# A change to a kernel

A Trainium2 kernel in raw Bass. Each change is traced through the code before it is run; then its result is given, and at the end why.

## The inputs

From the reference program:

~~~python
kernel_name = 'mk_dlrm_tower_d1_rec_r8_e1ff2c'
~~~

The reference program's inputs, by name, type and shape:

~~~text
r_bottom_mlp_out: float32 [512, 128]
ids: int32 [512, 27]
tbl_0: float32 [125000, 128]
tbl_1: float32 [12500, 128]
tbl_2: float32 [1000, 128]
tbl_3: float32 [1000, 128]
tbl_4: float32 [1250, 128]
tbl_5: float32 [1250, 128]
tbl_6: float32 [12500, 128]
tbl_7: float32 [12500, 128]
tbl_8: float32 [1250, 128]
tbl_9: float32 [12500, 128]
tbl_10: float32 [1000, 128]
tbl_11: float32 [1000, 128]
tbl_12: float32 [1000, 128]
tbl_13: float32 [12500, 128]
tbl_14: float32 [1000, 128]
tbl_15: float32 [1000, 128]
tbl_16: float32 [1250, 128]
tbl_17: float32 [1000, 128]
tbl_18: float32 [12500, 128]
tbl_19: float32 [1250, 128]
tbl_20: float32 [1000, 128]
tbl_21: float32 [1000, 128]
tbl_22: float32 [1250, 128]
tbl_23: float32 [12500, 128]
tbl_24: float32 [12500, 128]
tbl_25: float32 [1000, 128]
tbl_26: float32 [1000, 128]
W_top1: float32 [607, 512]
b_top1: float32 [512]
W_top2: float32 [512, 256]
b_top2: float32 [256]
W_top3: float32 [256, 1]
~~~

## The kernel

This version passes the check below.

~~~python
from contextlib import ExitStack
from itertools import combinations
import concourse.bass as bass
from concourse import mybir
F32 = mybir.dt.float32
F16 = mybir.dt.float16
F32R = mybir.dt.float32r
I32 = mybir.dt.int32
ALU = mybir.AluOpType
ACT = mybir.ActivationFunctionType
P = 128
QUAD = 32
PER_GRAM = P // QUAD
N_ONE_HOT = 9
PART_FROM = 3
WARM_UP = (20, 14)
TABLE_RING = 5
TABLE_K = 8
ACT_BLOCK = TABLE_K - 1
ONE_HOT_ROWS = 2048
def plan_tables(vocab):
    least = min(vocab)
    small = [f for f in range(len(vocab)) if vocab[f] == least and least % TABLE_K == 0 and least < ONE_HOT_ROWS]
    def runs_without(one_hot):
        runs = []
        for f in range(len(vocab)):
            if f in one_hot:
                continue
            if runs and runs[-1][-1] == f - 1 and len(runs[-1]) < 4:
                runs[-1].append(f)
            else:
                runs.append([f])
        return runs
    choices = [(*(f for f in fs if f != part), part) for fs in combinations(small, N_ONE_HOT) for part in fs]
    one_hot = min(choices, key=lambda fs: len(runs_without(fs)) + len(runs_without(fs[:-1])))
    return one_hot, runs_without(one_hot[:-1]), runs_without(one_hot)
def dlrm_tower_kernel(nc, bottom, ids, tables, w1, b1, w2, b2, w3, out):
    B, FEAT = ids.shape
    D = bottom.shape[1]
    N1, N2 = w1.shape[1], w2.shape[1]
    CHUNKS = B // P
    COLS = FEAT - 1
    TILES = -(-COLS // PER_GRAM)
    STAGED = TILES // 2
    LONG = COLS % PER_GRAM or PER_GRAM
    FIRST_TILE = [int(r >= LONG) for r in range(PER_GRAM)]
    FREE_ROW = STAGED * PER_GRAM + STAGED * PER_GRAM - LONG
    FREE = QUAD - FREE_ROW
    def place(f):
        t, r = divmod(f - 1, PER_GRAM)
        return r, FIRST_TILE[r] + t
    for f in range(1, FEAT):
        if place(f)[1] < STAGED:
            assert f <= FREE and f + STAGED * PER_GRAM <= FREE_ROW
    assert 2 * STAGED < TILES and COLS < QUAD
    GROUPS = P // PER_GRAM
    GSTEP = 128
    PER_UNIT = 8
    UNITS = GROUPS // PER_UNIT
    GRAM_ROWS = P - QUAD + COLS
    K1 = N1 // P
    PAIR_ROWS = FEAT * (FEAT - 1) // 2
    BANK = 512
    one_hot, *early_late = plan_tables([t.shape[0] for t in tables])
    runs = [early_late[c >= PART_FROM] for c in range(CHUNKS)]
    LAST = CHUNKS - 1
    *most, end_run = runs[LAST]
    runs[LAST] = [*most, end_run[:-1], end_run[-1:]]
    RUNS = [len(runs[c]) for c in range(CHUNKS)]
    LATE_RUNS = [2 * (c == LAST) for c in range(CHUNKS)]
    EARLY_RUNS = min(N_ONE_HOT - 1, RUNS[0])
    slot = {f: i for i, f in enumerate(f for run in runs[0] for f in run)}
    TBL_ROWS = tables[one_hot[0]].shape[0]
    TP = TBL_ROWS // TABLE_K
    TP16 = TP // 16 * 16
    BIAS_ROW = P - 1
    def chunks_of(n):
        return range(PART_FROM if n == N_ONE_HOT - 1 else 0, CHUNKS)
    def samples_of(n):
        return slice(chunks_of(n)[0] * P, B)
    pt_order = [("ids", 0), ("ids", 1)]
    for n in range(N_ONE_HOT):
        pt_order += [("ids", n + 2)] * (n + 2 < N_ONE_HOT) + [(0, n - 1)] * (0 < n <= EARLY_RUNS)
    pt_order += [(c, i) for c in range(CHUNKS) for i in range(RUNS[c]) if (c, i) >= (0, EARLY_RUNS)]
    with ExitStack() as ctx:
        def sb(name, shape, dt=F32):
            return ctx.enter_context(nc.sbuf_tensor(name, shape, dt))
        def ps(name, shape):
            return ctx.enter_context(nc.psum_tensor(name, shape, F32))
        def sem(name):
            return ctx.enter_context(nc.semaphore(name))
        ids_sb = sb("ids_sb", [P, CHUNKS * FEAT], I32)
        ids_h = sb("ids_h", [P, N_ONE_HOT, CHUNKS], F16)
        ids_b = sb("ids_b", [P, 2, B])
        row_i = sb("row_i", [P, TABLE_K], I32)
        row_f = sb("row_f", [P, TABLE_K])
        tbl = sb("tbl", [P, TABLE_RING, TABLE_K, D])
        high = sb("high", [P, 2, TABLE_K, D], F32R)
        low = sb("low", [P, 2, TABLE_K, D], F32R)
        hot = sb("hot", [P, 2, TABLE_K, B], F32R)
        away = sb("away", [P, B])
        rows = sb("rows", [P, 2, len(slot), D])
        ET = sb("ET", [P, CHUNKS, P, QUAD])
        Z = sb("Z", [P, 2, TILES, P])
        W1Z = sb("W1Z", [P, TILES - STAGED, N1])
        W1A = sb("W1A", [P, N1])
        W1B = sb("W1B", [P, N1])
        W1AB = sb("W1AB", [P, N1])
        W2S = sb("W2S", [P, K1, N2])
        W3S = sb("W3S", [P, N2])
        b2_sb = sb("b2_sb", [P, N2])
        ident = sb("ident", [P, P])
        ident_h = sb("ident_h", [P, P], F16)
        ones = sb("ones", [1, P])
        warm = sb("warm", [P, P], F16)
        bot = sb("bot", [P, CHUNKS, D])
        botT = sb("botT", [P, CHUNKS, P])
        H1T = sb("H1T", [P, K1, P])
        H2 = sb("H2", [P, N2])
        prod = sb("prod", [P, N2])
        y = sb("y", [P, CHUNKS])
        pT = [ps(f"pT{i}", [P, BANK]) for i in range(2)]
        pG = [ps(f"pG{i}", [P, PER_UNIT * GSTEP]) for i in range(2)]
        pH = ps("pH", [P, K1 * P])
        pF = ps("pF", [P, N2])
        spare_use = (LAST, RUNS[LAST] - 2)
        pH_last = pT[pt_order.index(spare_use) % 2]
        ids_in = sem("ids_in")
        tbl_in = [sem(f"tbl_in_{n}") for n in range(N_ONE_HOT)]
        bot_in = sem("bot_in")
        w1ab_in = sem("w1ab_in")
        weights_in = sem("weights_in")
        w1z_in = sem("w1z_in")
        rows_in = [[sem(f"rows_in_{c}_{i}") for i in range(RUNS[c])] for c in range(CHUNKS)]
        ident_zero = sem("ident_zero")
        ident_done = sem("ident_done")
        ident_h_done = sem("ident_h_done")
        row_i_done = sem("row_i_done")
        row_f_done = sem("row_f_done")
        ids_h_done = sem("ids_h_done")
        ids_spread = sem("ids_spread")
        ids_b_done = sem("ids_b_done")
        high_done = sem("high_done")
        low_done = sem("low_done")
        hot_done = sem("hot_done")
        away_done = sem("away_done")
        hot_act_done = sem("hot_act_done")
        looked_up = sem("looked_up")
        lookup_moved = sem("lookup_moved")
        pads_done = sem("pads_done")
        w1z_zeroed = sem("w1z_zeroed")
        w1ab_done = sem("w1ab_done")
        bot_transposed = sem("bot_transposed")
        bot_moved = sem("bot_moved")
        transposed = sem("transposed")
        et_act = sem("et_act")
        et_dve = sem("et_dve")
        grams = sem("grams")
        z_act = sem("z_act")
        z_dve = sem("z_dve")
        packed_long = sem("packed_long")
        packed_short = sem("packed_short")
        packed_pool = sem("packed_pool")
        warm_done = sem("warm_done")
        dense1 = sem("dense1")
        z_zeroed = sem("z_zeroed")
        ones_done = sem("ones_done")
        h1_done = sem("h1_done")
        dense2 = sem("dense2")
        h2_done = sem("h2_done")
        y_done = sem("y_done")
        out_done = sem("out_done")
        block = ctx.enter_context(nc.Block())
        def mover(i):
            return (et_dve, et_act)[i % 2]
        def moved_until(c, i):
            return sum(len(range(i % 2, RUNS[b], 2)) for b in range(c)) + i // 2 + 1
        def transposed_until(c, i):
            return sum(RUNS[:c]) + i + 1
        def pack(eng, c, r):
            return eng.dma_start(Z[QUAD * r + FREE_ROW:QUAD * (r + 1), c % 2, STAGED + FIRST_TILE[r]:2 * STAGED, :],
                                 Z[QUAD * r:QUAD * r + FREE, c % 2, FIRST_TILE[r]:STAGED, :])
        @block.sync
        def _(sp):
            sp.dma_start(ids_sb[:, :], ids.rearrange("(p c) f -> p (c f)", c=CHUNKS)).then_inc(ids_in, 16)
            for n, f in enumerate(one_hot):
                if n >= TABLE_RING:
                    sp.wait_ge(low_done, n - TABLE_RING + 1)
                t = tables[f].rearrange("(p k) d -> p k d", k=TABLE_K)
                sp.dma_start(tbl[0:TP16, n % TABLE_RING, :, :], t[0:TP16, :, :]).then_inc(tbl_in[n], 16)
                sp.dma_start(tbl[TP16:TP, n % TABLE_RING, :, :], t[TP16:TP, :, :]).then_inc(tbl_in[n], 16)
                if n == 1:
                    sp.dma_start(bot[:, :, :], bottom.rearrange("(p c) d -> p c d", c=CHUNKS)).then_inc(bot_in, 16)
            sp.dma_start(W1A[:, :], w1[0:D, :]).then_inc(w1ab_in, 16)
            sp.dma_start(W1B[:, :], w1[D + PAIR_ROWS:D + PAIR_ROWS + D, :]).then_inc(w1ab_in, 16)
            sp.wait_ge(w1z_zeroed, TILES - STAGED)
            for f in range(1, FEAT):
                r, t = place(f)
                to, row = (t, QUAD * r + FREE_ROW) if t < STAGED else (t - STAGED, QUAD * r)
                at = D + f * (f - 1) // 2
                sp.dma_start(W1Z[row:row + f, to, :], w1[at:at + f, :]).then_inc(w1z_in, 16)
            sp.dma_start(W1Z[BIAS_ROW:BIAS_ROW + 1, TILES - 1 - STAGED, :], b1.rearrange("(a n) -> a n", a=1)).then_inc(w1z_in, 16)
            sp.dma_start(b2_sb[:, :], b2.rearrange("(a n) -> a n", a=1).to_broadcast([P, N2])).then_inc(weights_in, 16)
            sp.dma_start(W2S[:, :, :], w2.rearrange("(k p) n -> p k n", p=P)).then_inc(weights_in, 16)
            sp.dma_start(W3S[:, :], w3.rearrange("n a -> a n").to_broadcast([P, N2])).then_inc(weights_in, 16)
            for c in range(CHUNKS):
                sp.wait_ge(z_dve, (c + 1) * UNITS)
                sp.wait_ge(z_act, (c + 1) * UNITS)
                for r in range(PER_GRAM - (c == LAST)):
                    pack(sp, c, r).then_inc(packed_long if r < LONG else packed_short, 16)
            sp.wait_ge(y_done, CHUNKS)
            sp.dma_start(out.rearrange("(p c) a -> p (c a)", c=CHUNKS), y[:, :]).then_inc(out_done, 16)
            sp.wait_ge(out_done, 16)
        @block.gpsimd
        def _(pool):
            pool.wait_ge(ident_zero, 1)
            pool.affine_select(out=ident[:, :], in_=ident[:, :], compare_op=ALU.not_equal, fill=1.0,
                               base=0, pattern=[[-1, P]], channel_multiplier=1).then_inc(ident_done, 1)
            pool.iota(row_i[:, :], pattern=[[1, TABLE_K]], base=0, channel_multiplier=TABLE_K).then_inc(row_i_done, 1)
            pool.wait_ge(ids_in, 16)
            for c in range(CHUNKS):
                for i, run in enumerate(runs[c]):
                    if c >= 2:
                        pool.wait_ge(transposed, transposed_until(c - 2, max(
                            j for j, before in enumerate(runs[c - 2]) if set(before) & set(run))))
                    for f in run:
                        pool.indirect_dma_start(
                            out=rows[:, c % 2, slot[f], :], out_offset=None, in_=tables[f][:, :],
                            in_offset=bass.IndirectOffsetOnAxis(ap=ids_sb[:, c * FEAT + f:c * FEAT + f + 1], axis=0),
                        ).then_inc(rows_in[c][i], 16)
            pool.wait_ge(z_dve, CHUNKS * UNITS)
            pool.wait_ge(z_act, CHUNKS * UNITS)
            pack(pool, LAST, PER_GRAM - 1).then_inc(packed_pool, 16)
        def move_run(engine_copy, eng, c, i):
            eng.wait_ge(transposed, transposed_until(c, i))
            f0, n = runs[c][i][0], len(runs[c][i])
            engine_copy(ET[:, c, :, f0:f0 + n].rearrange("d p f -> d f p"),
                        pT[pt_order.index((c, i)) % 2][:, 0:n * P].rearrange("d (f p) -> d f p", p=P)
                        ).then_inc(mover(i), 1)
        def move_gram(engine_copy, eng, c, u, half, moved):
            eng.wait_ge(grams, c * UNITS + u + 1)
            if c >= 2 and u == 0:
                eng.wait_ge(dense1, c - 1)
            src = pG[(c * UNITS + u) % 2][:, :].rearrange("m (j n) -> m j n", n=GSTEP)
            at = u * PER_UNIT * PER_GRAM
            for s in (2 * half, 2 * half + 1):
                for r in range(PER_GRAM):
                    n = len(range(r, COLS, PER_GRAM))
                    last = engine_copy(
                        Z[QUAD * r:QUAD * r + COLS, c % 2, FIRST_TILE[r]:FIRST_TILE[r] + n, at + s:at + PER_UNIT * PER_GRAM:PER_GRAM],
                        src[QUAD * s:QUAD * s + COLS, :, COLS * s + r:COLS * s + COLS:PER_GRAM].rearrange("m j t -> m t j"))
            last.then_inc(moved, 1)
        @block.scalar
        def _(act):
            def ids_and_high(n):
                act.wait_ge(ids_spread, n + 1)
                if n >= 2:
                    act.wait_ge(hot_done, (n - 1) * ACT_BLOCK)
                nc.scalar.copy(ids_b[:, n % 2, samples_of(n)],
                               pT[pt_order.index(("ids", n)) % 2][:, samples_of(n)]).then_inc(ids_b_done, 1)
                act.wait_ge(tbl_in[n], 32)
                if n >= 2:
                    act.wait_ge(looked_up, n - 1)
                nc.scalar.copy(high[0:TP, n % 2, :, :], tbl[0:TP, n % TABLE_RING, :, :]).then_inc(high_done, 1)
            def one_hot_block(n):
                act.wait_ge(ids_b_done, n + 1)
                if n:
                    act.wait_ge(hot_act_done, n)
                else:
                    act.wait_ge(row_f_done, 1)
                nc.scalar.activation(away[0:TP, samples_of(n)], ids_b[0:TP, n % 2, samples_of(n)], ACT.Abs, scale=-1.0,
                                     bias=row_f[0:TP, ACT_BLOCK:ACT_BLOCK + 1]).then_inc(away_done, 1)
                act.wait_ge(away_done, n + 1)
                if n >= 2:
                    act.wait_ge(looked_up, n - 1)
                nc.scalar.activation(hot[0:TP, n % 2, ACT_BLOCK, samples_of(n)], away[0:TP, samples_of(n)],
                                     ACT.Relu, scale=-1.0, bias=1.0).then_inc(hot_act_done, 1)
            def move_lookup(n):
                act.wait_ge(looked_up, n + 1)
                nc.scalar.copy(ET[:, chunks_of(n)[0]:CHUNKS, :, one_hot[n]].rearrange("d c p -> d (c p)"),
                               pG[n % 2][:, samples_of(n)]).then_inc(lookup_moved, 1)
            def zero_pads(c):
                nc.scalar.memzero(ET[:, c, :, FEAT:QUAD]).then_inc(pads_done, 1)
            ids_and_high(0)
            one_hot_block(0)
            for n in range(N_ONE_HOT):
                if n + 1 < N_ONE_HOT:
                    ids_and_high(n + 1)
                    one_hot_block(n + 1)
                if n:
                    move_lookup(n - 1)
                if n >= 2 and (n - 2) % 2 == 1 and n - 2 < EARLY_RUNS:
                    move_run(nc.scalar.copy, act, 0, n - 2)
                for t in range(2 * n, min(2 * n + 2, TILES - STAGED)):
                    nc.scalar.memzero(W1Z[:, t, :]).then_inc(w1z_zeroed, 1)
                if n == 3:
                    zero_pads(0)
            move_lookup(N_ONE_HOT - 1)
            def relu_h1(c):
                act.wait_ge(dense1, c + 1)
                half = K1 // 2
                for k in (0, half):
                    src = pH[:, k * P:(k + half) * P]
                    if c == LAST and k == half:
                        act.wait_ge(dense1, c + 2)
                        src = pH_last[:, 0:half * P]
                    nc.scalar.activation(H1T[:, k:k + half, :].rearrange("n k p -> n (k p)"),
                                         src, ACT.Relu).then_inc(h1_done, 1)
            def runs_of(c, first, end):
                for i in range(first, end):
                    if i % 2 == 1:
                        move_run(nc.scalar.copy, act, c, i)
            runs_of(0, max(N_ONE_HOT - 2, 0), RUNS[0])
            for c in range(CHUNKS):
                if c == 0:
                    act.wait_ge(z_zeroed, 1)
                    act.wait_ge(ones_done, 1)
                for u in range(UNITS):
                    move_gram(nc.scalar.copy, act, c, u, 1, z_act)
                if c + 1 < CHUNKS:
                    zero_pads(c + 1)
                before = RUNS[c + 1] - LATE_RUNS[c + 1] if c < LAST else 0
                runs_of(c + 1, 0, before)
                relu_h1(c)
                if c < LAST:
                    runs_of(c + 1, before, RUNS[c + 1])
        @block.vector
        def _(dve):
            nc.vector.memset(ident[:, :], 0.0).then_inc(ident_zero, 1)
            nc.vector.memset(warm[:, :], 0.0).then_inc(warm_done, 1)
            nc.vector.memset(Z[:, :, :, :], 0.0).then_inc(z_zeroed, 1)
            dve.wait_ge(ident_done, 1)
            nc.vector.tensor_copy(ident_h[:, :], ident[:, :]).then_inc(ident_h_done, 1)
            dve.wait_ge(row_i_done, 1)
            nc.vector.tensor_copy(row_f[:, :], row_i[:, :]).then_inc(row_f_done, 1)
            dve.wait_ge(ids_in, 16)
            ids_cf = ids_sb[:, :].rearrange("p (c f) -> p c f", f=FEAT)
            for n, f in enumerate(one_hot):
                nc.vector.tensor_copy(ids_h[:, n, :], ids_cf[:, :, f]).then_inc(ids_h_done, 1)
            dve.wait_ge(z_zeroed, 1)
            nc.vector.memset(Z[P - QUAD:P, :, TILES - 1, :], 1.0).then_inc(ones_done, 1)
            nc.vector.memset(ones[:, :], 1.0).then_inc(ones_done, 1)
            dve.wait_ge(row_f_done, 1)
            for n in range(N_ONE_HOT):
                dve.wait_ge(ids_b_done, n + 1)
                if n >= 2:
                    dve.wait_ge(looked_up, n - 1)
                for k in range(ACT_BLOCK):
                    if k == TABLE_K // 2:
                        dve.wait_ge(high_done, n + 1)
                        nc.vector.tensor_tensor(low[0:TP, n % 2, :, :], tbl[0:TP, n % TABLE_RING, :, :],
                                                high[0:TP, n % 2, :, :], ALU.subtract).then_inc(low_done, 1)
                    nc.vector.tensor_scalar(hot[0:TP, n % 2, k, samples_of(n)], ids_b[0:TP, n % 2, samples_of(n)],
                                            row_f[0:TP, k:k + 1], None, ALU.is_equal).then_inc(hot_done, 1)
                if n >= 2 and (n - 2) % 2 == 0 and n - 2 < EARLY_RUNS:
                    move_run(nc.vector.tensor_copy, dve, 0, n - 2)
            def dense3(c):
                dve.wait_ge(dense2, c + 1)
                if c == 0:
                    dve.wait_ge(weights_in, 3 * 16)
                if c:
                    dve.wait_ge(y_done, c)
                h2 = pF
                if c < LAST:
                    nc.vector.tensor_tensor(H2[:, :], pF[:, :], b2_sb[:, :], ALU.add).then_inc(h2_done, 1)
                    dve.wait_ge(h2_done, c + 1)
                    h2 = H2
                nc.vector.scalar_tensor_tensor(out=prod[:, :], in0=h2[:, :], scalar=0.0, in1=W3S[:, :],
                                               op0=ALU.max, op1=ALU.mult, accum_out=y[:, c:c + 1]).then_inc(y_done, 1)
            def runs_of(c, first, end):
                for i in range(first, end):
                    if i % 2 == 0:
                        move_run(nc.vector.tensor_copy, dve, c, i)
            runs_of(0, max(N_ONE_HOT - 2, 0), RUNS[0])
            dve.wait_ge(bot_transposed, 1)
            nc.vector.tensor_copy(botT[:, :, :].rearrange("d c p -> d (c p)"), pH[:, :]).then_inc(bot_moved, 1)
            dve.wait_ge(w1ab_in, 32)
            nc.vector.tensor_tensor(W1AB[:, :], W1A[:, :], W1B[:, :], ALU.add).then_inc(w1ab_done, 1)
            for c in range(CHUNKS):
                for u in range(UNITS):
                    move_gram(nc.vector.tensor_copy, dve, c, u, 0, z_dve)
                if c:
                    dense3(c - 1)
                if c + 1 < CHUNKS:
                    runs_of(c + 1, 0, RUNS[c + 1])
            dense3(CHUNKS - 1)
        @block.tensor
        def _(pe):
            def free_pt(use):
                k = pt_order.index(use)
                if k >= 2:
                    before = pt_order[k - 2]
                    if before[0] == "ids":
                        pe.wait_ge(ids_b_done, before[1] + 1)
                    else:
                        pe.wait_ge(mover(before[1]), moved_until(*before))
                return pT[k % 2]
            def spread_ids(n):
                pe.wait_ge(ids_h_done, n + 1)
                bank = free_pt(("ids", n))
                for c in chunks_of(n):
                    last = nc.tensor.matmul(bank[:, c * P:(c + 1) * P], ids_h[:, n, c:c + 1].to_broadcast([P, P]),
                                            ident_h[:, :], start=True, stop=True)
                last.then_inc(ids_spread, 1)
            def transpose_run(c, i):
                pe.wait_ge(rows_in[c][i], 16 * len(runs[c][i]))
                bank = free_pt((c, i))
                for x, f in enumerate(runs[c][i]):
                    last = nc.tensor.transpose(bank[:, x * P:(x + 1) * P], rows[:, c % 2, slot[f], :], ident[:, :])
                last.then_inc(transposed, 1)
            def dense_layer2(c):
                if 0 < c < LAST:
                    pe.wait_ge(h2_done, c)
                for k in range(K1):
                    if k % (K1 // 2) == 0:
                        pe.wait_ge(h1_done, 2 * c + k // (K1 // 2) + 1)
                    last = nc.tensor.matmul(pF[:, :], H1T[:, k, :], W2S[:, k, :],
                                            start=k == 0 and c < LAST, stop=k == K1 - 1)
                last.then_inc(dense2, 1)
            pe.wait_ge(warm_done, 1)
            for x in range(sum(WARM_UP)):
                if x == WARM_UP[0]:
                    pe.wait_ge(ident_h_done, 1)
                    spread_ids(0)
                    spread_ids(1)
                nc.tensor.matmul(pF[:, 0:P], warm[:, :], warm[:, :], start=True, stop=True)
            for n in range(N_ONE_HOT):
                if n == 1:
                    pe.wait_ge(bot_in, 16)
                    for c in range(CHUNKS):
                        last = nc.tensor.transpose(pH[:, c * P:(c + 1) * P], bot[:, c, :], ident[:, :])
                    last.then_inc(bot_transposed, 1)
                if n >= 2:
                    pe.wait_ge(lookup_moved, n - 1)
                half = TABLE_K // 2
                first, second = range(half), range(half, TABLE_K)
                for x, (part, blocks) in enumerate(((high, first), (low, first), (high, second), (low, second))):
                    if x < 2:
                        pe.wait_ge((high_done, low_done)[x], n + 1)
                    for k in blocks:
                        if part is high and k < ACT_BLOCK:
                            pe.wait_ge(hot_done, n * ACT_BLOCK + k + 1)
                        elif part is high:
                            pe.wait_ge(hot_act_done, n + 1)
                        last = nc.tensor.matmul(pG[n % 2][:, samples_of(n)], part[0:TP, n % 2, k, :],
                                                hot[0:TP, n % 2, k, samples_of(n)],
                                                start=x == 0 and k == 0, stop=x == 3 and k == TABLE_K - 1)
                last.then_inc(looked_up, 1)
                if n + 2 < N_ONE_HOT:
                    spread_ids(n + 2)
                if 0 < n <= EARLY_RUNS:
                    transpose_run(0, n - 1)
            for i in range(EARLY_RUNS, RUNS[0]):
                transpose_run(0, i)
            def dense_layer1(c, weights, acts, units=range(K1), first=False, last=False):
                for k in units:
                    bank, at, clears = pH, k, k == 0
                    if c == LAST and k >= K1 // 2:
                        bank, at, clears = pH_last, k - K1 // 2, k == K1 // 2
                    done = nc.tensor.matmul(bank[:, at * P:(at + 1) * P], weights[:, k * P:(k + 1) * P], acts,
                                            start=first and clears, stop=last, skip_group_check=True)
                return done
            def dense_layer1_bottom(c, units=range(K1)):
                if c:
                    pe.wait_ge(h1_done, 2 * c)
                else:
                    pe.wait_ge(bot_moved, 1)
                    pe.wait_ge(w1ab_done, 1)
                if c == LAST and K1 - 1 in units:
                    pe.wait_ge(mover(spare_use[1]), moved_until(*spare_use))
                dense_layer1(c, W1AB, botT[:, c, :], units, first=True)
            for c in range(CHUNKS):
                if c == CHUNKS - 1:
                    dense_layer1_bottom(c, range(K1 // 2))
                pe.wait_ge(pads_done, c + 1)
                for i in range(max(RUNS[c] - 2, 0), RUNS[c]):
                    pe.wait_ge(mover(i), moved_until(c, i))
                for u in range(UNITS):
                    k = c * UNITS + u
                    if k < 2 and c < PART_FROM:
                        pe.wait_ge(lookup_moved, N_ONE_HOT - (k % 2 != (N_ONE_HOT - 1) % 2))
                    elif k == 0:
                        pe.wait_ge(lookup_moved, N_ONE_HOT)
                    if k >= 2:
                        pe.wait_ge(z_dve, k - 1)
                        pe.wait_ge(z_act, k - 1)
                    for j in range(PER_UNIT):
                        s0 = PER_GRAM * (u * PER_UNIT + j)
                        four = ET[:, c, s0:s0 + PER_GRAM, :]
                        last = nc.tensor.matmul(pG[k % 2][0:GRAM_ROWS, j * GSTEP:j * GSTEP + PER_GRAM * COLS],
                                                four.rearrange("d s f -> d (s f)")[:, 0:GRAM_ROWS], four[:, :, 1:FEAT],
                                                start=True, stop=True)
                    last.then_inc(grams, 1)
                early = list(range(RUNS[c + 1] - LATE_RUNS[c + 1])) if c < LAST else []
                def next_run():
                    if early:
                        transpose_run(c + 1, early.pop(0))
                next_run()
                if c:
                    dense_layer2(c - 1)
                if c + 1 < LAST:
                    next_run()
                dense_layer1_bottom(c, range(K1 // 2, K1) if c == LAST else range(K1))
                next_run()
                if c == 0:
                    pe.wait_ge(weights_in, 3 * 16)
                    pe.wait_ge(ones_done, 1)
                    pe.wait_ge(w1z_in, 16 * (COLS + 1))
                pe.wait_ge(z_dve, (c + 1) * UNITS)
                pe.wait_ge(z_act, (c + 1) * UNITS)
                def pairs(t, units=range(K1), last=False):
                    return dense_layer1(c, W1Z[:, t - STAGED, :], Z[:, c % 2, t, :], units, last=last)
                for t in range(2 * STAGED, TILES):
                    pairs(t)
                    next_run()
                if c == 0:
                    next_run()
                if c == LAST:
                    pe.wait_ge(ones_done, 2)
                    pe.wait_ge(h2_done, c)
                    nc.tensor.matmul(pF[:, :], ones[0:1, :], b2_sb[0:1, :], start=True, stop=False)
                pe.wait_ge(packed_long, 16 * LONG * (c + 1))
                pairs(STAGED)
                next_run()
                pe.wait_ge(packed_short, 16 * ((PER_GRAM - LONG) * (c + 1) - (c == LAST)))
                if c == LAST:
                    pe.wait_ge(packed_pool, 16)
                end_tiles = range(STAGED + 1, 2 * STAGED)
                for units in ((range(K1 // 2), range(K1 // 2, K1)) if c == LAST else (range(K1),)):
                    for t in end_tiles:
                        done = pairs(t, units, last=t == end_tiles[-1])
                        if t != end_tiles[-1]:
                            next_run()
                    done.then_inc(dense1, 1)
                if c < LAST:
                    for i in range(RUNS[c + 1] - LATE_RUNS[c + 1], RUNS[c + 1]):
                        transpose_run(c + 1, i)
            dense_layer2(LAST)
def kernel(**inputs):
    import numpy as np
    import concourse.bacc as bacc
    from concourse.bass_utils import run_bass_kernel_spmd
    n_tables = sum(name.startswith("tbl_") for name in inputs)
    names = ["r_bottom_mlp_out", "ids"] + [f"tbl_{i}" for i in range(n_tables)] + ["W_top1", "b_top1", "W_top2", "b_top2", "W_top3"]
    nc = bacc.Bacc("TRN2", target_bir_lowering=False, num_devices=1)
    arrays, aps = {}, {}
    for name in names:
        a = np.ascontiguousarray(inputs[name])
        arrays[f"in_{name}"] = a
        aps[name] = nc.dram_tensor(f"in_{name}", a.shape, mybir.dt.from_np(a.dtype), kind="ExternalInput").ap()
    out = nc.dram_tensor("out_y", (inputs["ids"].shape[0], 1), F32, kind="ExternalOutput").ap()
    dlrm_tower_kernel(nc, aps["r_bottom_mlp_out"], aps["ids"], [aps[f"tbl_{i}"] for i in range(n_tables)],
                      aps["W_top1"], aps["b_top1"], aps["W_top2"], aps["b_top2"], aps["W_top3"], out)
    r = run_bass_kernel_spmd(nc, [arrays], core_ids=[0])
    return r.results[0]["out_y"]
~~~

## The check

Each version is built for the chip and then run in the instruction-level simulator with its race detector on. The run must end, and the outputs must be finite and agree with the reference within bounds. A version can fail by a data race, a semaphore race, a deadlock, NaN or inf, wrong values, a read of memory that it has not written, or a refusal by the build. The simulator fills memory that was never written with NaN and refuses most reads of bytes that still belong to an earlier tile.

## Change 1, to the kernel above

~~~diff
--- before.py
+++ after.py
@@ -68,7 +68,8 @@
     runs[LAST] = [*most, end_run[:-1], end_run[-1:]]
     RUNS = [len(runs[c]) for c in range(CHUNKS)]
     LATE_RUNS = [2 * (c == LAST) for c in range(CHUNKS)]
-    EARLY_RUNS = min(N_ONE_HOT - 1, RUNS[0])
+    EARLY_RUNS = min(N_ONE_HOT - 2, RUNS[0])
+    DVE_LATER = max(N_ONE_HOT - 5, 0)
     slot = {f: i for i, f in enumerate(f for run in runs[0] for f in run)}
     TBL_ROWS = tables[one_hot[0]].shape[0]
     TP = TBL_ROWS // TABLE_K
@@ -79,7 +80,7 @@
     def samples_of(n):
         return slice(chunks_of(n)[0] * P, B)
     pt_order = [("ids", 0), ("ids", 1)]
-    for n in range(N_ONE_HOT):
+    for n in range(N_ONE_HOT - 1):
         pt_order += [("ids", n + 2)] * (n + 2 < N_ONE_HOT) + [(0, n - 1)] * (0 < n <= EARLY_RUNS)
     pt_order += [(c, i) for c in range(CHUNKS) for i in range(RUNS[c]) if (c, i) >= (0, EARLY_RUNS)]
     with ExitStack() as ctx:
@@ -122,7 +123,9 @@
         pT = [ps(f"pT{i}", [P, BANK]) for i in range(2)]
         pG = [ps(f"pG{i}", [P, PER_UNIT * GSTEP]) for i in range(2)]
         pH = ps("pH", [P, K1 * P])
-        pF = ps("pF", [P, N2])
+        pF = ps("pF", [P, BANK])
+        h2_psum = pF[:, 0:N2]
+        looked_up_psum = [pG[n % 2] for n in range(N_ONE_HOT - 1)] + [pF]
         spare_use = (LAST, RUNS[LAST] - 2)
         pH_last = pT[pt_order.index(spare_use) % 2]
         ids_in = sem("ids_in")
@@ -206,7 +209,7 @@
             for c in range(CHUNKS):
                 sp.wait_ge(z_dve, (c + 1) * UNITS)
                 sp.wait_ge(z_act, (c + 1) * UNITS)
-                for r in range(PER_GRAM - (c == LAST)):
+                for r in [r for r in range(PER_GRAM) if (c, r) != (LAST, LONG - 1)]:
                     pack(sp, c, r).then_inc(packed_long if r < LONG else packed_short, 16)
             sp.wait_ge(y_done, CHUNKS)
             sp.dma_start(out.rearrange("(p c) a -> p (c a)", c=CHUNKS), y[:, :]).then_inc(out_done, 16)
@@ -230,7 +233,7 @@
                         ).then_inc(rows_in[c][i], 16)
             pool.wait_ge(z_dve, CHUNKS * UNITS)
             pool.wait_ge(z_act, CHUNKS * UNITS)
-            pack(pool, LAST, PER_GRAM - 1).then_inc(packed_pool, 16)
+            pack(pool, LAST, LONG - 1).then_inc(packed_pool, 16)
         def move_run(engine_copy, eng, c, i):
             eng.wait_ge(transposed, transposed_until(c, i))
             f0, n = runs[c][i][0], len(runs[c][i])
@@ -247,7 +250,8 @@
                 for r in range(PER_GRAM):
                     n = len(range(r, COLS, PER_GRAM))
                     last = engine_copy(
-                        Z[QUAD * r:QUAD * r + COLS, c % 2, FIRST_TILE[r]:FIRST_TILE[r] + n, at + s:at + PER_UNIT * PER_GRAM:PER_GRAM],
+                        Z[QUAD * r:QUAD * r + COLS, c % 2, FIRST_TILE[r]:FIRST_TILE[r] + n,
+                          at + s:at + PER_UNIT * PER_GRAM:PER_GRAM],
                         src[QUAD * s:QUAD * s + COLS, :, COLS * s + r:COLS * s + COLS:PER_GRAM].rearrange("m j t -> m t j"))
             last.then_inc(moved, 1)
         @block.scalar
@@ -278,7 +282,7 @@
             def move_lookup(n):
                 act.wait_ge(looked_up, n + 1)
                 nc.scalar.copy(ET[:, chunks_of(n)[0]:CHUNKS, :, one_hot[n]].rearrange("d c p -> d (c p)"),
-                               pG[n % 2][:, samples_of(n)]).then_inc(lookup_moved, 1)
+                               looked_up_psum[n][:, samples_of(n)]).then_inc(lookup_moved, 1)
             def zero_pads(c):
                 nc.scalar.memzero(ET[:, c, :, FEAT:QUAD]).then_inc(pads_done, 1)
             ids_and_high(0)
@@ -295,7 +299,6 @@
                     nc.scalar.memzero(W1Z[:, t, :]).then_inc(w1z_zeroed, 1)
                 if n == 3:
                     zero_pads(0)
-            move_lookup(N_ONE_HOT - 1)
             def relu_h1(c):
                 act.wait_ge(dense1, c + 1)
                 half = K1 // 2
@@ -310,13 +313,15 @@
                 for i in range(first, end):
                     if i % 2 == 1:
                         move_run(nc.scalar.copy, act, c, i)
-            runs_of(0, max(N_ONE_HOT - 2, 0), RUNS[0])
+            runs_of(0, N_ONE_HOT - 2, RUNS[0])
             for c in range(CHUNKS):
                 if c == 0:
                     act.wait_ge(z_zeroed, 1)
                     act.wait_ge(ones_done, 1)
                 for u in range(UNITS):
                     move_gram(nc.scalar.copy, act, c, u, 1, z_act)
+                if c == 0:
+                    move_lookup(N_ONE_HOT - 1)
                 if c + 1 < CHUNKS:
                     zero_pads(c + 1)
                 before = RUNS[c + 1] - LATE_RUNS[c + 1] if c < LAST else 0
@@ -341,7 +346,7 @@
             nc.vector.memset(Z[P - QUAD:P, :, TILES - 1, :], 1.0).then_inc(ones_done, 1)
             nc.vector.memset(ones[:, :], 1.0).then_inc(ones_done, 1)
             dve.wait_ge(row_f_done, 1)
-            for n in range(N_ONE_HOT):
+            def one_hot_and_low(n):
                 dve.wait_ge(ids_b_done, n + 1)
                 if n >= 2:
                     dve.wait_ge(looked_up, n - 1)
@@ -352,7 +357,9 @@
                                                 high[0:TP, n % 2, :, :], ALU.subtract).then_inc(low_done, 1)
                     nc.vector.tensor_scalar(hot[0:TP, n % 2, k, samples_of(n)], ids_b[0:TP, n % 2, samples_of(n)],
                                             row_f[0:TP, k:k + 1], None, ALU.is_equal).then_inc(hot_done, 1)
-                if n >= 2 and (n - 2) % 2 == 0 and n - 2 < EARLY_RUNS:
+            for n in range(N_ONE_HOT - 1):
+                one_hot_and_low(n)
+                if n >= 2 and (n - 2) % 2 == 0 and n - 2 < min(EARLY_RUNS, DVE_LATER):
                     move_run(nc.vector.tensor_copy, dve, 0, n - 2)
             def dense3(c):
                 dve.wait_ge(dense2, c + 1)
@@ -360,22 +367,23 @@
                     dve.wait_ge(weights_in, 3 * 16)
                 if c:
                     dve.wait_ge(y_done, c)
-                h2 = pF
+                h2 = h2_psum
                 if c < LAST:
-                    nc.vector.tensor_tensor(H2[:, :], pF[:, :], b2_sb[:, :], ALU.add).then_inc(h2_done, 1)
+                    nc.vector.tensor_tensor(H2[:, :], h2_psum, b2_sb[:, :], ALU.add).then_inc(h2_done, 1)
                     dve.wait_ge(h2_done, c + 1)
-                    h2 = H2
-                nc.vector.scalar_tensor_tensor(out=prod[:, :], in0=h2[:, :], scalar=0.0, in1=W3S[:, :],
+                    h2 = H2[:, :]
+                nc.vector.scalar_tensor_tensor(out=prod[:, :], in0=h2, scalar=0.0, in1=W3S[:, :],
                                                op0=ALU.max, op1=ALU.mult, accum_out=y[:, c:c + 1]).then_inc(y_done, 1)
             def runs_of(c, first, end):
                 for i in range(first, end):
                     if i % 2 == 0:
                         move_run(nc.vector.tensor_copy, dve, c, i)
-            runs_of(0, max(N_ONE_HOT - 2, 0), RUNS[0])
+            runs_of(0, DVE_LATER, RUNS[0])
             dve.wait_ge(bot_transposed, 1)
             nc.vector.tensor_copy(botT[:, :, :].rearrange("d c p -> d (c p)"), pH[:, :]).then_inc(bot_moved, 1)
             dve.wait_ge(w1ab_in, 32)
             nc.vector.tensor_tensor(W1AB[:, :], W1A[:, :], W1B[:, :], ALU.add).then_inc(w1ab_done, 1)
+            one_hot_and_low(N_ONE_HOT - 1)
             for c in range(CHUNKS):
                 for u in range(UNITS):
                     move_gram(nc.vector.tensor_copy, dve, c, u, 0, z_dve)
@@ -409,12 +417,14 @@
                     last = nc.tensor.transpose(bank[:, x * P:(x + 1) * P], rows[:, c % 2, slot[f], :], ident[:, :])
                 last.then_inc(transposed, 1)
             def dense_layer2(c):
-                if 0 < c < LAST:
+                if c == 0:
+                    pe.wait_ge(lookup_moved, N_ONE_HOT)
+                elif c < LAST:
                     pe.wait_ge(h2_done, c)
                 for k in range(K1):
                     if k % (K1 // 2) == 0:
                         pe.wait_ge(h1_done, 2 * c + k // (K1 // 2) + 1)
-                    last = nc.tensor.matmul(pF[:, :], H1T[:, k, :], W2S[:, k, :],
+                    last = nc.tensor.matmul(h2_psum, H1T[:, k, :], W2S[:, k, :],
                                             start=k == 0 and c < LAST, stop=k == K1 - 1)
                 last.then_inc(dense2, 1)
             pe.wait_ge(warm_done, 1)
@@ -424,14 +434,7 @@
                     spread_ids(0)
                     spread_ids(1)
                 nc.tensor.matmul(pF[:, 0:P], warm[:, :], warm[:, :], start=True, stop=True)
-            for n in range(N_ONE_HOT):
-                if n == 1:
-                    pe.wait_ge(bot_in, 16)
-                    for c in range(CHUNKS):
-                        last = nc.tensor.transpose(pH[:, c * P:(c + 1) * P], bot[:, c, :], ident[:, :])
-                    last.then_inc(bot_transposed, 1)
-                if n >= 2:
-                    pe.wait_ge(lookup_moved, n - 1)
+            def look_up(n):
                 half = TABLE_K // 2
                 first, second = range(half), range(half, TABLE_K)
                 for x, (part, blocks) in enumerate(((high, first), (low, first), (high, second), (low, second))):
@@ -442,10 +445,19 @@
                             pe.wait_ge(hot_done, n * ACT_BLOCK + k + 1)
                         elif part is high:
                             pe.wait_ge(hot_act_done, n + 1)
-                        last = nc.tensor.matmul(pG[n % 2][:, samples_of(n)], part[0:TP, n % 2, k, :],
+                        last = nc.tensor.matmul(looked_up_psum[n][:, samples_of(n)], part[0:TP, n % 2, k, :],
                                                 hot[0:TP, n % 2, k, samples_of(n)],
                                                 start=x == 0 and k == 0, stop=x == 3 and k == TABLE_K - 1)
                 last.then_inc(looked_up, 1)
+            for n in range(N_ONE_HOT - 1):
+                if n == 1:
+                    pe.wait_ge(bot_in, 16)
+                    for c in range(CHUNKS):
+                        last = nc.tensor.transpose(pH[:, c * P:(c + 1) * P], bot[:, c, :], ident[:, :])
+                    last.then_inc(bot_transposed, 1)
+                if n >= 2:
+                    pe.wait_ge(lookup_moved, n - 1)
+                look_up(n)
                 if n + 2 < N_ONE_HOT:
                     spread_ids(n + 2)
                 if 0 < n <= EARLY_RUNS:
@@ -477,10 +489,8 @@
                     pe.wait_ge(mover(i), moved_until(c, i))
                 for u in range(UNITS):
                     k = c * UNITS + u
-                    if k < 2 and c < PART_FROM:
-                        pe.wait_ge(lookup_moved, N_ONE_HOT - (k % 2 != (N_ONE_HOT - 1) % 2))
-                    elif k == 0:
-                        pe.wait_ge(lookup_moved, N_ONE_HOT)
+                    if k == 0:
+                        pe.wait_ge(lookup_moved, N_ONE_HOT - 1)
                     if k >= 2:
                         pe.wait_ge(z_dve, k - 1)
                         pe.wait_ge(z_act, k - 1)
@@ -515,16 +525,17 @@
                     next_run()
                 if c == 0:
                     next_run()
+                    look_up(N_ONE_HOT - 1)
                 if c == LAST:
                     pe.wait_ge(ones_done, 2)
                     pe.wait_ge(h2_done, c)
-                    nc.tensor.matmul(pF[:, :], ones[0:1, :], b2_sb[0:1, :], start=True, stop=False)
-                pe.wait_ge(packed_long, 16 * LONG * (c + 1))
+                    nc.tensor.matmul(h2_psum, ones[0:1, :], b2_sb[0:1, :], start=True, stop=False)
+                pe.wait_ge(packed_long, 16 * (LONG * (c + 1) - (c == LAST)))
+                if c == LAST:
+                    pe.wait_ge(packed_pool, 16)
                 pairs(STAGED)
                 next_run()
-                pe.wait_ge(packed_short, 16 * ((PER_GRAM - LONG) * (c + 1) - (c == LAST)))
-                if c == LAST:
-                    pe.wait_ge(packed_pool, 16)
+                pe.wait_ge(packed_short, 16 * (PER_GRAM - LONG) * (c + 1))
                 end_tiles = range(STAGED + 1, 2 * STAGED)
                 for units in ((range(K1 // 2), range(K1 // 2, K1)) if c == LAST else (range(K1),)):
                     for t in end_tiles:
~~~

### Trace

1. Hunks, in order.
- `EARLY_RUNS` falls to at most 7. New `DVE_LATER = 4`.
- The `pt_order` loop runs n = 0..7.
- `pF` widens to `BANK` columns. `h2_psum` and `looked_up_psum` are added, and lookup 8 targets `pF`.
- On chunk LAST the pack for r = LONG-1 moves from SP to Pool.
- `move_gram` only gets a line break.
- ACT: `move_lookup` reads `looked_up_psum[n]`, and lookup 8 is now moved after chunk 0's `move_gram` calls.
- DVE: the one-hot work becomes `one_hot_and_low`, with n = 8 placed after `w1ab_done`. Run moves i >= 4 go after the loop. `dense3` uses `h2_psum`.
- PE: `dense_layer2(0)` waits on `lookup_moved` 9. `look_up` becomes a function, and `look_up(8)` sits in chunk 0 after two `next_run()` calls. The gram wait becomes `lookup_moved` 8.
- The `packed_long`, `packed_short` and `packed_pool` waits are regrouped.

2. Sizes. `botT` has CHUNKS*P columns and is copied from `pH[:, :]` with K1*P, so CHUNKS = K1. A lookup writes B columns in one matmul, so B <= 512. PART_FROM = 3 needs a fourth chunk, so B = 512, CHUNKS = 4 and LAST = 3.
PSUM bytes per partition: pT 2*2048, pG 2*4096, pH 2048, pF 2048, in total 16384, exactly the 16 KiB there are. The wider `pF` is one bank, and lookup 8 writes columns 384:512 of it. UNITS = 128/4/8 = 4. The inputs list has 27 tables. FEAT 27 fits the assertions (COLS 26, LONG 2, TILES 7, STAGED 3), with 19 features outside the eight full one-hots, hence at least 5 runs of at most 4.

3. Does `pt_order` still match PE's order? List: ids0, ids1, ids2, ids3, (0,0), ids4, (0,1), ..., ids8 at index 13, (0,5) at 14, (0,6) at 15, then (0,7) onwards. PE issues `spread_ids(n + 2)` and then `transpose_run(0, n - 1)` for n up to 7, then `range(EARLY_RUNS, RUNS[0])`. They agree.

4. Can delaying DVE's move of (0,4) block PE? At n = 6 `transpose_run(0,5)` is index 14, and index 12 is (0,4), so PE waits for `et_dve` 3. DVE reaches that move after `one_hot_and_low(7)`, which needs `ids_b_done` 8, `looked_up` 6 and `high_done` 8. ACT's `ids_and_high(7)` needs `ids_spread` 8 (PE n = 5), `hot_done` 42 and `looked_up` 6. All precede PE's block. DVE then waits for `transposed` 5, given at n = 5. No cycle here.
(0,6) at index 15 waits for `ids_b_done` 9. ACT gives it at its n = 7 from `ids_spread` 9, `hot_done` 49 and `looked_up` 7, all available.

5. ACT run moves: i = 1, 3, 5 at n = 3, 5, 7, then `runs_of(0, 7, RUNS[0])`. DVE: i = 0, 2 at n = 2, 4, then from 4. No run is lost or moved twice, and the order per mover agrees with `moved_until`.

6. Inputs of `look_up(8)`. DVE's `one_hot_and_low(8)` waits for `ids_b_done` 9 and `looked_up` 7, which protects slot 0 of `hot` and `low` from lookup 6. It comes before DVE's first `move_gram`. `high_done` 9 and `hot_act_done` 9 come from ACT's n = 7 trip. The operands are ready before PE gets there.

7. pG before the first gram: `lookup_moved` 8 at k = 0 covers lookups 0..7, so both pG tensors are free. Chunk 0's features come from runs and lookups 0..7. Lookup 8 writes only `ET[:, 3, ...]`, read in chunk 3 after `dense_layer2(0)` has waited for `lookup_moved` 9. That same wait protects `pF` from being overwritten while ACT reads it.

8. Packs. With LONG = 2, SP's r = 0 and r = 1 packs arrive for chunks 0..2 and its r = 0 pack for chunk 3, so `packed_long` ends at 112. The wait is 16*(2*4 - 1) = 112, and `packed_pool` 16 comes before `pairs(STAGED)`, which reads the rows Pool packs. `packed_short` at LAST is 16*2*4 = 128, and SP issues 8 such packs. The counts balance.

9. Now ACT around chunk 0. Its order is four `move_gram(..., 0, u, 1, z_act)`, then `move_lookup(N_ONE_HOT - 1)`, starting with `act.wait_ge(looked_up, n + 1)`, which is 9. Only after that come `zero_pads(1)` and `runs_of(c + 1, 0, before)`, which moves (1,1), (1,3) and so on. Does PE need any of those moves before it raises `looked_up` to 9?

10. PE in chunk 0 after the grams, with `early` = all runs of chunk 1 (`LATE_RUNS[1]` = 0):
- first `next_run()`: (1,0);
- `if c + 1 < LAST`: 1 < 3, so (1,1);
- after `dense_layer1_bottom(0)`: (1,2);
- after the z waits, t in `range(2 * STAGED, TILES)` has one tile, since STAGED = TILES // 2 and 2*STAGED < TILES: `pairs(6)`, then (1,3);
- `if c == 0`: (1,4), then `look_up(8)`.

11. Bank waits for these. (1,0) and (1,1) wait for the last two runs of chunk 0, moved before the grams. (1,2) stands two after (1,0), mover `et_dve`. DVE runs `runs_of(1, ...)` right after its four `move_gram` calls, so it is given. (1,3) stands two after (1,1): `pe.wait_ge(mover(1), moved_until(1, 1))`, that is `et_act` at all of chunk 0's odd runs plus one. ACT increments it only by moving (1,1).

12. Could ACT have moved (1,1) earlier? Its calls for chunk 1 stand only after `move_lookup(8)` in the c = 0 trip. `looked_up` is 8 then, since PE has finished lookups 0..7 and `look_up(8)` stands behind (1,3) in PE's program order. PE waits for `et_act`, ACT waits for `looked_up` 9. DVE cannot break this: after (1,0) and (1,2) it waits for a later `transposed` or for `grams`, and it increments neither semaphore. Before the change, `move_lookup(8)` and lookup 8 both stood before chunk 0's grams, so this circle did not exist.

13. The circle needs run (1,3), so at least four runs in chunk 1. With 19 remaining features and at most four per run that holds. `GSTEP = 128` for `PER_GRAM * COLS` columns and a split at `DVE_LATER = 4` point to a large count too.

14. Weighing. Pack counts, pF reuse, PSUM space and the delayed DVE moves all close. The circular wait of steps 9 to 12 does not depend on timing. The forecast is a deadlock in chunk 0, with PE at the bank wait of `transpose_run(1, 3)` and ACT at `looked_up` 9. The remaining doubt is the unprinted run count.

Verdict before the run: it deadlocks (chance of passing: 4 in 100).

### Result

The version deadlocked.

~~~text
DeadlockException: Deadlock detected!
simulate(): machine quiescent with 33 timeline(s) still parked — deadlock:
  core 0 I-116: parked on SemWait { wait: SyncWait { sync_type: semaphore, id: 164, ant_name: Some("z_dve"), wait_mode: sem_ge_imm, wait_value: Some(8), wait_reg: None }, receive_overhead_ns: 0 }
  core 0 I-1422: parked on SemWait { wait: SyncWait { sync_type: semaphore, id: 160, ant_name: Some("et_act"), wait_mode: sem_ge_imm, wait_value: Some(4), wait_reg: None }, receive_overhead_ns: 29 }
  core 0 I-349: parked on SemWait { wait: SyncWait { sync_type: semaphore, id: 159, ant_name: Some("transposed"), wait_mode: sem_ge_imm, wait_value: Some(10), wait_reg: None }, receive_overhead_ns: 8 }
  core 0 I-554: parked on SemWait { wait: SyncWait { sync_type: semaphore, id: 152, ant_name: Some("looked_up"), wait_mode: sem_ge_imm, wait_value: Some(9), wait_reg: None }, receive_overhead_ns: 8 }
[cut]
~~~

## Trying a fix

Steps 11 and 12 found it: PE parks on `et_act` 4, the move of (1,1) after chunk 0's three odd runs, and ACT on `looked_up` 9. ACT's `move_lookup(N_ONE_HOT - 1)` must follow its chunk 1 moves; PE's deferred lookup stays put.

~~~diff
--- before.py
+++ after.py
@@ -321,10 +321,10 @@
                 for u in range(UNITS):
                     move_gram(nc.scalar.copy, act, c, u, 1, z_act)
-                if c == 0:
-                    move_lookup(N_ONE_HOT - 1)
                 if c + 1 < CHUNKS:
                     zero_pads(c + 1)
                 before = RUNS[c + 1] - LATE_RUNS[c + 1] if c < LAST else 0
                 runs_of(c + 1, 0, before)
+                if c == 0:
+                    move_lookup(N_ONE_HOT - 1)
                 relu_h1(c)
                 if c < LAST:
~~~

ACT moves (1,1) and (1,3) without lookup 8, so PE reaches `look_up(N_ONE_HOT - 1)`. PE transposes the later odd runs without needing `lookup_moved` 9. That count is first needed in `dense_layer2(0)`, in chunk 1, and ACT supplies it before `relu_h1(0)`. The column in `ET` is read only in chunk 3, and `pF` stays guarded. No count or space changes. The risk is a fault in the later chunks, which the hang kept from running; their pack counts balance. Chance of passing: 92 in 100.

The patched version passed the check.

The run confirms the cure: the circle is gone and no second fault showed. It was not run on a chip. The cause's "must follow its chunk 1 moves" is too wide: only (1,1) has to precede `move_lookup(N_ONE_HOT - 1)`. The patch gives up moving lookup 8 before (1,3) and (1,5), the latter transposed only after the `packed_long` wait. The call could stand right behind (1,1).

## Why change 1 failed

Each engine's stream is in order, and `free_pt` reuses a pT bank only after the entry two places earlier in `pt_order`, a run or an ids spread, has been moved. A consumer may therefore not wait for late work while it still owes a release that the producer needs first.

The original kernel had lookup 8 and its move before chunk 0's grams. A chip would hang as well, since unsatisfiable semaphore waits are a hang cause the Trainium skill names in "Debugging Trainium Hangs".

The trace in hindsight. The forecast of a deadlock was right; steps 9 to 12 decided it.

The message also settles step 13's run count. `et_act` 4 means three odd runs, so six or seven. With PE stopped at (1,3), `transposed` is the run count plus 3; a parked wait for 10 leaves six.

Step 3 is then false in "(0,6) at 15, then (0,7) onwards": index 15 is (1,0). Its "for n up to 7" is false too: with six runs `EARLY_RUNS` is 6, so at n = 7 PE issues neither a spread nor a transpose. Step 4 is false in "(0,6) at index 15" for the same reason. It also lists `looked_up` 7 among what `ids_b_done` 9 needs; in `ids_and_high` that wait stands after the `ids_b` copy and guards only `high`. Step 11 is false in "(1,0) and (1,1) wait for the last two runs of chunk 0": (1,0) waits for `ids_b_done` 9, and only (1,1) waits for a run, (0,5).

Steps 2, 8 and 13, and the 6 of `pairs(6)` in step 10, rested on the table count. The patched version passed, which agrees with step 14 that the pack counts, the reuse of `pF` and the delayed DVE moves close.

To carry over. When a late piece of work is moved into the middle of two engines' in-order streams, list on each engine what stands before it, and check that the producer needs none of the buffer releases the consumer issues only after waiting for it.
